# A change to a kernel

A Trainium2 kernel in raw Bass. Each change is traced through the code before it is run; then its result is given, and at the end why.

## The inputs

From the reference program:

~~~python
kernel_name = 'mk_gnn_ffn_d1_gnn_r32_f297f7'
~~~

The reference program's inputs, by name, type and shape:

~~~text
x: float32 [625, 256]
src: int32 [20000]
dst: int32 [20000]
edge_attr_256: float32 [20000, 256]
L0_gnn_W1f: float32 [768, 256]
L0_gnn_b1f: float32 [256]
L0_gnn_W2f: float32 [256, 256]
L0_gnn_b2f: float32 [256]
L0_gnn_W1m: float32 [768, 256]
L0_gnn_b1m: float32 [256]
L0_gnn_W2m: float32 [256, 256]
L0_gnn_b2m: float32 [256]
L0_gnn_g_int: float32 [256]
L0_gnn_beta_int: float32 [256]
L0_gnn_g_bn: float32 [256]
L0_gnn_beta_bn: float32 [256]
L0_ffn_Wg: float32 [256, 8]
L0_ffn_bg: float32 [8]
L0_ffn_bias: float32 [8]
L0_ffn_W1: float32 [8, 256, 512]
L0_ffn_b1: float32 [8, 512]
L0_ffn_W2: float32 [8, 512, 256]
L0_ffn_b2: float32 [8, 256]
~~~

## The kernel

This version passes the check below. Parts that the changes do not touch are left out, as marked.

~~~python
from contextlib import ExitStack
import concourse.bass as bass
from concourse import mybir
F32 = mybir.dt.float32
F32R = mybir.dt.float32r
I32 = mybir.dt.int32
ALU = mybir.AluOpType
ACT = mybir.ActivationFunctionType
AX_X = mybir.AxisListType.X
P = 128
def gnn_moe(nc, x, src, dst, edge_attr, W1f, b1f, W2f, b2f, W1m, b1m, W2m, b2m,
            g_int, beta_int, g_bn, beta_bn, Wg, bg, bias, W1, b1, W2, b2, out):
    N, F = x.shape
    E = edge_attr.shape[0]
    NE, _, H = W1.shape
    TP = 125
    ROWS = ((0, TP // 16 * 16), (TP // 16 * 16, TP))
    NT = N // TP
    T = 4
    TE = P
# ... lines 21 to 25 left out
    KF = F // P
    KH = H // P
    F2 = 2 * F
    C = F2 // P
    EPS = 1e-5
    assert N == NT * TP and 0 < LAST <= 32 and NG % 4 == 0 and F == KF * P and F2 <= 512
    NPAD = N + N % 2
    HALF = [(0, 314), (314, NPAD)]
    PASSES = ((0, 0), (0, 1), (1, 0))
# ... lines 35 to 43 left out
    def spread(v, n):
        return v.rearrange("(a f) -> a f", a=1).broadcast_to((TP, n))
    whole = ExitStack()
    with whole:
        def sb(stack, name, shape, dt=F32, side="left"):
            return stack.enter_context(nc.sbuf_tensor(name, shape, dt, side=side))
        def ps(stack, name, shape, dt=F32):
            return stack.enter_context(nc.psum_tensor(name, shape, dt))
        def sems(stack, *names):
            return [stack.enter_context(nc.semaphore(n)) for n in names]
        x_sb = sb(whole, "x_sb", [TP, NT, F])
        xln = sb(whole, "xln", [TP, NT, F])
        ident = sb(whole, "ident", [P, P])
        ln_stats = sb(whole, "ln_stats", [TP, NT, 6])
# ... lines 58 to 64 stand in the diff
        ea_in = sems(whole, "ea_in0", "ea_in1")
        idx_in, idx_ok = sems(whole, "idx_in", "idx_ok")
        got_dst = sems(whole, *(f"got_dst{b}" for b in range(4)))
        got_src = sems(whole, *(f"got_src{b}" for b in range(4)))
        idx_num = sb(whole, "idx_num", [TE, NG, 2 * T])
        warm = sb(whole, "warm", [TP, 1])
        hv_hi, hv_lo = sems(whole, "hv_hi", "hv_lo")
        zg_stored = sems(whole, "zg_stored0", "zg_stored1")
        hv_stored = sems(whole, "hv_stored0", "hv_stored1")
# ... lines 74 to 76 left out
        hvT_hl = [[sb(msg_mem, f"hvT{b}_{n}", [P, KF, G], F32R, side="right") for n in ("hi", "lo")]
# ... lines 78 to 89 left out
        def load_ea(sp, g, b, short=False):
# ... lines 91 to 99 left out
        with ExitStack() as s:
# ... lines 101 to 113 left out
            (x_in, b_in, w_in2, zeroed, ident_ok, dve_done, std_ok, xln_ok, xT_psum, xT_hi, xT_lo, wab_hi,
             wab_lo0, wab_lo, row_psum, dst_ok, src_ok, ids_clear, ids_float, ids_psum, ids_spread) = sems(
# ... lines 116 to 118 left out
            wab_in = sems(s, "wdst_in", "wsrc_in")
            with nc.Block(no_gpsimd_drain=True) as block:
                @block.sync
                def _(sp):
                    for lo, up in ROWS:
                        sp.dma_start(x_sb[lo:up], x_v[lo:up]).then_inc(x_in, 16)
# ... lines 125 to 132 left out
                    for b, v in enumerate((b1f, b1m)):
                        sp.dma_start(b1_bc[:, b * F:(b + 1) * F], spread(v, F)).then_inc(b_in, 16)
                    load_ea(sp, 0, 0)
                    for b, w in enumerate((W1f, W1m)):
                        sp.dma_start(w1raw[:, :, b * F:(b + 1) * F],
                                     w[2 * F:3 * F, :].rearrange("(k p) n -> p k n", p=P)).then_inc(w_in2, 16)
                    for b, w in enumerate((W2f, W2m)):
                        sp.dma_start(w2raw[:, b * KF:(b + 1) * KF, :],
                                     w.rearrange("(k p) n -> p k n", p=P)).then_inc(w_in2, 16)
                    for t in range(NT):
                        sp.wait_ge(dst_ok, t + 1)
                        for lo, up in ROWS:
                            sp.dma_start(table_dst[t * TP + lo:t * TP + up, :],
                                         rows[0][lo:up, t, :]).then_inc(dst_stored, 16)
                    load_ea(sp, 1, 1)
                    for t in range(NT):
                        sp.wait_ge(src_ok, t + 1)
# ... lines 150 to 156 stand in the diff
                    nc.gpsimd.memset(row_int[:], -1).then_inc(ids_clear, 1)
                    nc.gpsimd.memset(warm[:], 1.0)
                    nc.gpsimd.memset(idx_num[:, NF, :], 0.0).then_inc(zeroed, 1)
                    nc.gpsimd.memset(ident[:], 0.0).then_inc(zeroed, 1)
                    pool.wait_ge(zeroed, 2)
                    nc.gpsimd.affine_select(out=ident[:], in_=ident[:], compare_op=ALU.not_equal, fill=1.0,
                                            base=0, pattern=[[-1, P]], channel_multiplier=1).then_inc(ident_ok, 1)
# ... lines 164 to 174 left out
                def _(dve):
                    dve.wait_ge(x_in, 32)
                    for t in range(NT):
                        nc.vector.bn_stats(ln_stats[:, t, :], x_sb[:, t, :]).then_inc(dve_done, 1)
                    for t in range(NT):
                        dve.wait_ge(dve_done, t + 1)
                        nc.vector.bn_aggr(ln_mv[:, t, :], ln_stats[:, t, :]).then_inc(dve_done, 1)
                    dve.wait_ge(dve_done, 2 * NT)
                    nc.vector.tensor_scalar(ln_std[:], ln_mv[:, :, 1], EPS, None, ALU.add).then_inc(dve_done, 1)
                    dve.wait_ge(std_ok, 1)
                    nc.vector.reciprocal(ln_std[:], ln_std[:]).then_inc(dve_done, 1)
                    dve.wait_ge(dve_done, 2 * NT + 2)
                    def normalize(t):
                        nc.vector.tensor_scalar(xln[:, t, :], x_sb[:, t, :], ln_mv[:, t, 0:1], ln_std[:, t:t + 1],
                                                ALU.subtract, ALU.mult).then_inc(xln_ok, 1)
                    def x_lo(t):
                        dve.wait_ge(xT_hi, t + 1)
                        nc.vector.tensor_tensor(xT_hl[1][:, :, t * TP:(t + 1) * TP], p_xT[t % 4],
                                                xT_hl[0][:, :, t * TP:(t + 1) * TP], ALU.subtract).then_inc(xT_lo, 1)
                    def dst_weights_lo(k):
                        dve.wait_ge(wab_hi, 1)
                        nc.vector.tensor_tensor(w1ab_hl[1][:, 0, k], w1ab[:, 0, k], w1ab_hl[0][:, 0, k],
                                                ALU.subtract).then_inc(wab_lo0, 1)
                    def add_bias(t):
                        dve.wait_ge(row_psum, t + 1)
                        nc.vector.tensor_tensor(rows[0][:, t, :], p_row[t % 4], b1_bc[:], ALU.add).then_inc(dst_ok, 1)
# ... lines 201 to 213 left out
                    nc.vector.tensor_tensor(w1ab_hl[1][:, 1], w1ab[:, 1], w1ab_hl[0][:, 1],
                                            ALU.subtract).then_inc(wab_lo, 1)
# ... lines 216 to 533 left out
                    groups(pe, step)
        edge_mem.close()
        agg = sb(whole, "agg", [TP, NT, F])
        raw1 = [sb(whole, f"raw1_{b}", [P, KF, H]) for b in range(2)]
# ... lines 538 to 543 stand in the diff
            sp.dma_start(raw1[b][:], W1[e].rearrange("(k p) n -> p k n", p=P)).then_inc(raw_in[b], 16)
            sp.dma_start(raw2[b][:], W2[e].rearrange("(k p) n -> p k n", p=P)).then_inc(raw_in[b], 16)
        with ExitStack() as s:
            mv = sb(s, "mv", [P, KF, 2])
            tmp = sb(s, "tmp", [P, 4, KF])
            msgT = sb(s, "msgT", [P, KF, G])
            msg = sb(s, "msg", [TE, 2, T, F], F32R)
            onehot = [sb(s, f"onehot{b}", [TE, T, N], F32R) for b in range(2)]
            node_id = sb(s, "node_id", [TE, N])
# ... lines 553 to 557 left out
            (chain, std2_ok, bn_ok, zero_ok, gate_ok, v_psum, msgT_ok, msg_psum,
             msg_hi, msg_lo, onehot_free, summed, agg_ok) = sems(
                s, "chain", "std2_ok", "bn_ok", "zero_ok", "gate_ok", "v_psum", "msgT_ok",
                "msg_psum", "msg_hi", "msg_lo", "onehot_free", "summed", "agg_ok")
            with nc.Block(no_gpsimd_drain=True) as block:
                @block.sync
                def _(sp):
# ... lines 565 to 567 left out
                    with sp.Fori(1, NQUAD) as i:
                        for b in range(4):
                            g = 4 * i + b
                            sp.wait_ge(hv_lo, g - 3)
                            load_hidden(sp, g, b)
                            sp.wait_ge(msgT_ok, KF * (g - 3))
# ... lines 574 to 579 stand in the diff
                                   allow_small_or_imprecise_dtypes=True).then_inc(ids_ok, 1)
                    def step(i, b, first=False, last=False):
                        if not (last and b >= 2):
                            split_hidden(pool, 4 * i + b + 2, (b + 2) % 4)
                        if last and b >= 2:
                            e = b - 2
                            pool.wait_ge(w1e_hi, e + 1)
                            nc.gpsimd.tensor_tensor(w1e[e][1][:], raw1[e][:], w1e[e][0][:],
                                                    ALU.subtract).then_inc(w1e_lo, 1)
                            pool.wait_ge(w2e_hi, e + 1)
                            nc.gpsimd.tensor_tensor(w2e[e][1][:], raw2[e][:], w2e[e][0][:],
                                                    ALU.subtract).then_inc(w2e_lo, 1)
                    groups(pool, step)
                @block.scalar
                def _(act):
                    def sigmoid(i, b):
                        act.wait_ge(gate_in[b], 16 * i + 16)
                        for j in range(KF):
                            nc.scalar.activation(gate[b][:, j, :], gate[b][:, j, :], ACT.Sigmoid,
                                                 bias=tmp[:, 3, j:j + 1],
                                                 scale=tmp[:, 1, j:j + 1]).then_inc(gate_ok, 1)
                    def step(i, b, first=False, last=False):
# ... lines 602 to 612 left out
                        if last:
                            act.wait_ge(raw_in[b // 2], 32)
                            if b % 2 == 0:
                                nc.scalar.copy(w1e[b // 2][0][:], raw1[b // 2][:]).then_inc(w1e_hi, 1)
                            else:
                                nc.scalar.copy(w2e[b // 2][0][:], raw2[b // 2][:]).then_inc(w2e_hi, 1)
                    nc.scalar.activation(warm[:], warm[:], ACT.Sqrt)
                    act.wait_ge(chain, 2)
                    nc.scalar.activation(tmp[:, 0, :], tmp[:, 0, :], ACT.Sqrt).then_inc(std2_ok, 1)
                    act.wait_ge(bn_ok, 1)
                    sigmoid(0, 0)
                    groups(act, step)
                    act.wait_ge(summed, 1)
# ... lines 626 to 632 stand in the diff
                    dve.wait_ge(chain, 1)
                    nc.vector.tensor_scalar(tmp[:, 0, :], mv[:, :, 1], EPS, None, ALU.add).then_inc(chain, 1)
                    nc.vector.tensor_tensor(tmp[:, 2, :], mv[:, :, 0], vecs[:, 2, :], ALU.add).then_inc(chain, 1)
                    dve.wait_ge(chain, 3)
                    nc.vector.tensor_tensor(tmp[:, 2, :], vecs[:, 2, :], tmp[:, 2, :],
                                            ALU.subtract).then_inc(chain, 1)
                    dve.wait_ge(std2_ok, 1)
                    nc.vector.reciprocal(tmp[:, 1, :], tmp[:, 0, :]).then_inc(chain, 1)
                    dve.wait_ge(chain, 5)
                    nc.vector.tensor_tensor(tmp[:, 1, :], tmp[:, 1, :], vecs[:, 0, :], ALU.mult).then_inc(chain, 1)
                    dve.wait_ge(chain, 6)
                    nc.vector.tensor_tensor(tmp[:, 3, :], tmp[:, 2, :], tmp[:, 1, :], ALU.mult).then_inc(chain, 1)
                    dve.wait_ge(chain, 7)
                    nc.vector.tensor_tensor(tmp[:, 3, :], tmp[:, 3, :], vecs[:, 1, :], ALU.add).then_inc(bn_ok, 1)
# ... lines 647 to 650 left out
                    def message(j, g, b, w=G):
                        dve.wait_ge(v_psum, KF * g + j + 1)
                        dve.wait_ge(gate_ok, KF * g + j + 1)
                        nc.vector.scalar_tensor_tensor(out=msgT[:, j, 0:w], in0=p_v[j][:, 0:w],
                                                       scalar=vecs[:, 3, j:j + 1], in1=gate[b][:, j, 0:w],
                                                       op0=ALU.add, op1=ALU.mult).then_inc(msgT_ok, 1)
# ... lines 657 to 665 left out
                    def step(i, b, first=False, last=False):
                        g = 4 * i + b
                        rows, nt = (LAST, 1) if last and b == 3 else (TE, T)
                        for j in range(KF):
                            dve.wait_ge(msg_hi, KF * g + j + 1)
                            nc.vector.tensor_tensor(msg[0:rows, 1, 0:nt, j * P:(j + 1) * P], p_msg[j][0:rows, 0:nt],
                                                    msg[0:rows, 0, 0:nt, j * P:(j + 1) * P],
                                                    ALU.subtract).then_inc(msg_lo, 1)
# ... lines 674 to 689 left out
                    nc.vector.tensor_copy(agg[:, 2:4, :], p_agg[1][:]).then_inc(agg_ok, 1)
                    nc.vector.tensor_copy(agg[:, 4, :], p_agg[2][:, 0, :]).then_inc(agg_ok, 1)
                @block.tensor
                def _(pe):
# ... lines 694 to 704 left out
                    def step(i, b, first=False, last=False):
                        g = 4 * i + b
                        for j in range(KF):
                            pe.wait_ge(msgT_ok, KF * g + j + 1)
                            for t, n in tiles(last and b == 3):
                                done = nc.tensor.transpose(p_msg[j][0:n, t, :], msgT[:, j, t * TE:t * TE + n],
                                                           ident[:])
                            done.then_inc(msg_psum, 1)
# ... lines 713 to 725 left out
                    for bank in p_agg:
                        nc.tensor.matmul(bank[:], zeros_r[:, 0:TP], zeros_r[:], start=True, stop=False)
                    pe.wait_ge(active_in, 16)
                    groups(pe, step)
                    for bank in p_agg:
                        last = nc.tensor.matmul(bank[:], zeros_r[:, 0:TP], zeros_r[:], start=False, stop=True)
                    last.then_inc(summed, 1)
        msg_mem.close()
        with ExitStack() as s:
            NH = 2 * KH
            ND = 3
            acc = sb(s, "acc", [TP, NT, F])
            weight = sb(s, "weight", [TP, NT, NE])
# ... lines 739 to 753 stand in the diff
            wT = sb(s, "wT", [NE, NT, TP])
            b1e = [sb(s, f"b1e{b}", [P, KH]) for b in range(2)]
            hid = [sb(s, f"hid{b}", [P, 314]) for b in range(4)]
            hT_hl = [[sb(s, f"hT{b}_{n}", [P, KH, NPAD], F32R) for n in ("hi", "lo")] for b in range(2)]
            p_h = [ps(s, f"p_h{b}", [P, 512]) for b in range(4)]
            p_y01 = [ps(s, f"p_y{b}", [P, 512]) for b in range(2)]
# ... lines 760 to 795 stand in the diff
                            sp.wait_ge(w1e_lo, e - 1)
                            sp.dma_start(raw1[b][:], W1[e].rearrange("(k p) n -> p k n", p=P)).then_inc(
                                raw_in[b], 16)
# ... lines 799 to 801 left out
                    for t in range(NT):
                        sp.wait_ge(y_added, NT * NE - NT + t + 1)
                        for lo, up in ROWS:
                            sp.dma_start(out_v[lo:up, t, :], acc[lo:up, t, :]).then_inc(out_in, 16)
# ... lines 806 to 826 stand in the diff
                        nc.gpsimd.tensor_tensor(xnT[:, :, cols], xnT_hl[0][:, :, cols], xnT_hl[1][:, :, cols],
                                                ALU.add).then_inc(xnT_ok, 1)
# ... lines 829 to 864 stand in the diff
                        act.wait_ge(h_psum, NH * (e - 1))
                        nc.scalar.copy(w1e[b][0][:], raw1[b][:]).then_inc(w1e_hi, 1)
                        nc.scalar.copy(b1e[b][:], b1T[:, bass.ds(e * KH, KH)]).then_inc(bias_ok, 1)
                    def split2(i, b):
                        act.wait_ge(y_psum, NT * (2 * i + b - 1))
                        nc.scalar.copy(w2e[b][0][:], raw2[b][:]).then_inc(w2e_hi, 1)
                    hidden(0, 0, first=True, start=True)
                    nc.scalar.activation(warm[:], warm[:], ACT.Exp)
                    hidden(0, 1, pieces=range(2), first=True)
                    act.wait_ge(log_ok, 1)
                    nc.scalar.activation(expd, diff, ACT.Exp).then_inc(exp_ok, 1)
                    hidden(0, 1, pieces=range(2, KH), first=True)
# ... lines 877 to 890 left out
                def _(dve):
                    done = [0]
                    def then(ins):
# ... lines 894 to 957 stand in the diff
                                                ALU.subtract).then_inc(w1e_lo, 1)
                    def split2(i, b):
                        dve.wait_ge(w2e_hi, 2 * i + b + 1)
                        nc.vector.tensor_tensor(w2e[b][1][:], raw2[b][:], w2e[b][0][:],
                                                ALU.subtract).then_inc(w2e_lo, 1)
                    def add(i, b, tiles=range(NT), first=False):
                        e = 2 * i + b
                        for t in tiles:
                            dve.wait_ge(y_psum, NT * e + t + 1)
                            if not first:
                                dve.wait_ge(y_added, NT * e - NT + t + 1)
                            nc.vector.scalar_tensor_tensor(out=acc[:, t, :], in0=p_y[(b + t) % 2],
                                                           scalar=weight[:, t, bass.ds(e, 1)],
                                                           in1=x_sb[:, t, :] if first else acc[:, t, :],
                                                           op0=ALU.mult, op1=ALU.add).then_inc(y_added, 1)
                    def pick(table, top, number, chosen):
                        then(nc.vector.tensor_reduce(top, table, AX_X, ALU.max))
                        then(nc.vector.tensor_tensor(pen, table, over_experts(top), ALU.is_lt))
                        then(nc.vector.scalar_tensor_tensor(out=pen, in0=pen, scalar=float(NE), in1=expert_id[:],
                                                            op0=ALU.mult, op1=ALU.add))
# ... lines 978 to 986 stand in the diff
                    then(nc.vector.scalar_tensor_tensor(out=rest, in0=pick1, scalar=-3.0e38, in1=logit,
                                                        op0=ALU.mult, op1=ALU.add))
                    pick(rest, top2, id2, pick2)
                    nc.vector.tensor_tensor(diff, top2, top1, ALU.subtract).then_inc(log_ok, 1)
                    hidden_lo(0, 1, range(KH - 1))
                    dve.wait_ge(exp_ok, 1)
                    then(nc.vector.tensor_scalar(w1st, expd, 1.0, None, ALU.add))
                    then(nc.vector.reciprocal(w1st, w1st))
                    then(nc.vector.tensor_tensor(w2nd, expd, w1st, ALU.mult))
                    then(nc.vector.tensor_tensor(pick1, pick1, over_experts(w1st), ALU.mult))
                    then(nc.vector.tensor_tensor(pick2, pick2, over_experts(w2nd), ALU.mult))
                    nc.vector.tensor_tensor(weight[:], pick1, pick2, ALU.add).then_inc(weight_ok, 1)
                    hidden_lo(0, 1, range(KH - 1, KH))
                    dve.wait_ge(weight_ok, 1)
# ... lines 1001 to 1003 left out
                    dve.wait_ge(wT_psum, 1)
                    nc.vector.tensor_copy(wT[:, 0:4, :], p_a[0:NE, 0:4 * TP].rearrange(
                        "e (t n) -> e t n", t=4)).then_inc(wT_ok, 1)
                    nc.vector.tensor_copy(wT[:, 4, :], p_b[0:NE, 0:TP]).then_inc(wT_ok, 1)
# ... lines 1008 to 1023 left out
                    hidden_lo(NE // 2 - 1, 1)
                    add(NE // 2 - 1, 0, early)
                    split2(NE // 2 - 1, 1)
                    add(NE // 2 - 1, 0, late)
                    before = NT * (NE - 1)
                    for t in range(NT):
                        dve.wait_ge(b2_psum, 1 + (t + 1) // 5)
                        dve.wait_ge(y_added, before)
                        bank = b2_bank[t // 2][0:TP, (t % 2) * F:(t % 2 + 1) * F]
                        nc.vector.tensor_tensor(acc[:, t, :], bank, acc[:, t, :], ALU.add).then_inc(b2_ok, 1)
                    dve.wait_ge(b2_ok, NT)
# ... lines 1035 to 1051 stand in the diff
                            last = nc.tensor.transpose(p_xnT[t][:, k, :], xln[:, t, k * P:(k + 1) * P],
                                                       ident[0:TP, 0:TP])
                        last.then_inc(xnT_psum, 1)
# ... lines 1055 to 1073 stand in the diff
                        pe.wait_ge(h_split, NH * e + NH)
                        for t in range(NT):
                            if not (first and t < 2):
                                pe.wait_ge(y_added, NT * e + t - 1)
                            q = 0
                            for k in range(KH):
                                for wp, dp in PASSES:
                                    last = nc.tensor.matmul(p_y[(b + t) % 2],
                                                            hT_hl[b][dp][:, k, t * TP:(t + 1) * TP],
                                                            w2e[b][wp][:, k, :], start=q == 0,
# ... lines 1084 to 1091 stand in the diff
                        for k in range(KF):
                            last = nc.tensor.matmul(p_log[:, t, :], xnT[:, k, t * TP:(t + 1) * TP], wg_sb[:, k, :],
                                                    start=k == 0, stop=k == KF - 1)
                    last.then_inc(log_psum, 1)
                    first_product(0, 1)
                    second_product(0, 0, first=True)
                    pe.wait_ge(weight_ok, 1)
                    pe.wait_ge(b1T_ok, 1)
                    for t in range(NT):
                        to = p_a[0:NE, t * TP:(t + 1) * TP] if t < 4 else p_b[0:NE, 0:TP]
                        last = nc.tensor.transpose(to, weight[:, t, :], ident[0:TP, 0:TP])
                    last.then_inc(wT_psum, 1)
# ... lines 1104 to 1108 left out
                    pe.wait_ge(wT_ok, 2)
                    for t in range(NT):
                        if t == 4:
                            pe.wait_ge(h_split, NH * NE)
                        bank = b2_bank[t // 2][0:TP, (t % 2) * F:(t % 2 + 1) * F]
# ... lines 1114 to 1136 left out
~~~

## The check

Each version is built for the chip and then run in the instruction-level simulator with its race detector on. The run must end, and the outputs must be finite and agree with the reference within bounds. A version can fail by a data race, a semaphore race, a deadlock, NaN or inf, wrong values, a read of memory that it has not written, or a refusal by the build. The simulator fills memory that was never written with NaN and refuses most reads of bytes that still belong to an earlier tile.

## Change 1, to the kernel above

~~~diff
--- before.py
+++ after.py
@@ -58,7 +58,7 @@
         ln_mv = sb(whole, "ln_mv", [TP, NT, 2])
         ln_std = sb(whole, "ln_std", [TP, NT])
         gate_stats = sb(whole, "gate_stats", [P, KF, NG * 6])
-        vecs = sb(whole, "vecs", [P, 4, KF])
+        vecs = sb(whole, "vecs", [P, 6, KF])
         dst_stored, src_stored, v_in, w1_split, w2_split = sems(
             whole, "dst_stored", "src_stored", "v_in", "w1_split", "w2_split")
         w2v_hl = [sb(whole, f"w2v_{n}", [P, KF, F], F32R) for n in ("hi", "lo")]
@@ -150,7 +150,7 @@
                         for lo, up in ROWS:
                             sp.dma_start(table_src[t * TP + lo:t * TP + up, :],
                                          rows[1][lo:up, t, :]).then_inc(src_stored, 16)
-                    for n, v in enumerate((g_int, beta_int, b2f, b2m)):
+                    for n, v in enumerate((g_int, beta_int, b2f, b2m, g_bn, beta_bn)):
                         sp.dma_start(vecs[:, n, :], column(v), allow_slow_non_contiguous=True).then_inc(v_in, 16)
                 @block.gpsimd
                 def _(pool):
@@ -538,6 +538,11 @@
         raw2 = [sb(whole, f"raw2_{b}", [P, KH, F]) for b in range(2)]
         w1e = [[sb(whole, f"w1e{b}_{n}", [P, KF, H], F32R) for n in ("hi", "lo")] for b in range(2)]
         w2e = [[sb(whole, f"w2e{b}_{n}", [P, KH, F], F32R) for n in ("hi", "lo")] for b in range(2)]
+        gate_b = sb(whole, "gate_b", [TP, 2, NE])
+        wg_sb = sb(whole, "wg_sb", [P, KF, NE])
+        b1_sb = sb(whole, "b1_sb", [NE * KH, P])
+        b2_sb = sb(whole, "b2_sb", [NE, F])
+        (n_in,) = sems(whole, "n_in")
         raw_in = sems(whole, "raw_in0", "raw_in1")
         w1e_hi, w1e_lo, w2e_hi, w2e_lo = sems(whole, "w1e_hi", "w1e_lo", "w2e_hi", "w2e_lo")
         def load_expert(sp, e, b):
@@ -574,6 +579,11 @@
                             load_gates(sp, g, b)
                     for b in range(2):
                         load_expert(sp, b, b)
+                    for n, v in enumerate((bg, bias)):
+                        sp.dma_start(gate_b[:, n, :], spread(v, NE)).then_inc(n_in, 16)
+                    sp.dma_start(wg_sb[:], Wg.rearrange("(k p) e -> p k e", p=P)).then_inc(n_in, 16)
+                    sp.dma_start(b1_sb[:], b1.rearrange("e (m p) -> (e m) p", p=P)).then_inc(n_in, 16)
+                    sp.dma_start(b2_sb[:], b2).then_inc(n_in, 16)
                 @block.gpsimd
                 def _(pool):
                     nc.gpsimd.iota(node_id[:], pattern=[[1, N]], base=0, channel_multiplier=0,
@@ -626,7 +636,7 @@
                     nc.scalar.copy(agg[:, 0:2, :], p_agg[0][:]).then_inc(agg_ok, 1)
                 @block.vector
                 def _(dve):
-                    dve.wait_ge(v_in, 64)
+                    dve.wait_ge(v_in, 96)
                     for j in range(KF):
                         last = nc.vector.bn_aggr(mv[:, j, :], gate_stats[:, j, :])
                     last.then_inc(chain, 1)
@@ -739,15 +749,11 @@
             xnT = sb(s, "xnT", [P, KF, NPAD])
             xnT_hl = [sb(s, f"xnT_{n}", [P, KF, NPAD], F32R) for n in ("hi", "lo")]
             b1T = sb(s, "b1T", [P, NE * KH])
-            ones = sb(s, "ones", [TP, TP])
-            bn_rows = sb(s, "bn_rows", [TP, 2, F])
-            gate_b = sb(s, "gate_b", [TP, 2, NE])
             dev = sb(s, "dev", [TP, NT, F])
-            sq = sb(s, "sq", [TP, NT, F])
-            rs = sb(s, "rs", [TP, F])
-            wg_sb = sb(s, "wg_sb", [P, KF, NE])
-            b1_sb = sb(s, "b1_sb", [NE * KH, P])
-            b2_sb = sb(s, "b2_sb", [NE, F])
+            st_rows = sb(s, "st_rows", [TP, 2, F])
+            bn_st = sb(s, "bn_st", [P, KF, 12])
+            bn_mv = sb(s, "bn_mv", [P, KF, 2])
+            bn_col = sb(s, "bn_col", [P, 5, KF])
             expert_id = sb(s, "expert_id", [TP, NT, NE])
             rt = sb(s, "rt", [TP, 5, NT, NE])
             rs1 = sb(s, "rs1", [TP, 8, NT])
@@ -760,36 +766,36 @@
             p_y = [bank[0:TP, 0:F] for bank in p_y01]
             p_a = ps(s, "p_a", [P, 512])
             p_b = ps(s, "p_b", [P, 512])
-            p_sum, p_var = p_h[0][0:TP, 0:F], p_h[1][0:TP, 0:F]
+            p_aggT = [[p_h[k][:, 0:4 * TP], p_h[2][:, k * TP:(k + 1) * TP]] for k in range(KF)]
+            p_st = p_h[3][0:TP, 0:2 * F]
             p_xnT = [bank[:, 0:KF * TP].rearrange("p (k n) -> p k n", k=KF)
-                     for bank in (p_h[2], p_h[3], p_y01[0], p_y01[1], p_b)]
+                     for bank in (p_h[0], p_h[1], p_h[2], p_b, p_y01[0])]
+            p_b1T = p_y01[1][:, 0:NE * KH]
             b2_bank = (p_a, p_b, p_h[0])
             p_log = p_b[0:TP, 0:NT * NE].rearrange("p (t e) -> p t e", t=NT)
-            (n_in, ids2_ok, ones_ok, chain2, pre_add, dev_ok, sum_psum, sq_ok, var_psum, std3_ok, std4_ok,
-             x1_ok, xn_ok, xnT_psum, xnT_hi, xnT_lo, log_psum, log_ok, exp_ok, weight_ok, wT_psum, wT_ok,
+            (ids2_ok, chain2, aggT_psum, bn_done, var_ok, std3_ok, scale_ok, shift_ok, st_psum, st_copied,
+             scaled, shifted, pool_norm, joined, eps_ok, std4_ok, x1_ok, ln_done, xn_ok, xnT_psum, xnT_hi, xnT_lo, log_psum, log_ok, exp_ok, weight_ok, wT_psum, wT_ok,
              b1_psum, b1T_ok, b2_psum, b2_ok, pad_ok, h_psum, hid_ok, h_split, y_psum, y_added, out_in,
-             bias_ok, xnT_ok, rs_ok, norm_ok) = sems(
-                s, "n_in", "ids2_ok", "ones_ok", "chain2", "pre_add", "dev_ok", "sum_psum", "sq_ok", "var_psum",
-                "std3_ok", "std4_ok", "x1_ok", "xn_ok", "xnT_psum", "xnT_hi_s", "xnT_lo_s", "log_psum",
+             bias_ok, xnT_ok) = sems(
+                s, "ids2_ok", "chain2", "aggT_psum", "bn_done", "var_ok", "std3_ok", "scale_ok", "shift_ok",
+                "st_psum", "st_copied", "scaled", "shifted", "pool_norm", "joined", "eps_ok", "std4_ok", "x1_ok",
+                "ln_done", "xn_ok", "xnT_psum", "xnT_hi_s", "xnT_lo_s", "log_psum",
                 "log_ok", "exp_ok", "weight_ok", "wT_psum", "wT_ok", "b1_psum", "b1T_ok", "b2_psum",
                 "b2_ok", "pad_ok", "h_psum", "hid_ok", "h_split", "y_psum", "y_added", "out_in", "bias_ok",
-                "xnT_ok", "rs_ok", "norm_ok")
+                "xnT_ok")
             logit, pick1, pick2, pen, rest = (rt[:, n] for n in range(5))
             top1, top2, diff, expd, id1, id2, w1st, w2nd = (rs1[:, n, :] for n in range(8))
             def over_experts(v):
                 return v.rearrange("p (t a) -> p t a", a=1).broadcast_to((TP, NT, NE))
             def over_nodes(v):
                 return v.rearrange("p (a e) -> p a e", a=1).broadcast_to((TP, NT, NE))
+            def parts(pieces, halves_first=False):
+                if halves_first:
+                    return [(q * KH + m, m, lo, up) for q, (lo, up) in enumerate(HALF) for m in pieces]
+                return [(2 * m + q, m, lo, up) for m in pieces for q, (lo, up) in enumerate(HALF)]
             with nc.Block(no_gpsimd_drain=True) as block:
                 @block.sync
                 def _(sp):
-                    for n, v in enumerate((g_bn, beta_bn)):
-                        sp.dma_start(bn_rows[:, n, :], spread(v, F)).then_inc(n_in, 16)
-                    for n, v in enumerate((bg, bias)):
-                        sp.dma_start(gate_b[:, n, :], spread(v, NE)).then_inc(n_in, 16)
-                    sp.dma_start(wg_sb[:], Wg.rearrange("(k p) e -> p k e", p=P)).then_inc(n_in, 16)
-                    sp.dma_start(b1_sb[:], b1.rearrange("e (m p) -> (e m) p", p=P)).then_inc(n_in, 16)
-                    sp.dma_start(b2_sb[:], b2).then_inc(n_in, 16)
                     with sp.Fori(1, NE // 2) as i:
                         for b in range(2):
                             e = 2 * i + b
@@ -806,21 +812,20 @@
                     sp.wait_ge(out_in, 32 * NT)
                 @block.gpsimd
                 def _(pool):
-                    pool.wait_ge(n_in, 16 * 7)
-                    for t in range(NT):
-                        nc.gpsimd.tensor_tensor(xln[:, t, :], xln[:, t, :], bn_rows[:, 1, :],
-                                                ALU.add).then_inc(pre_add, 1)
                     nc.gpsimd.iota(expert_id[:], pattern=[[0, NT], [1, NE]], base=0, channel_multiplier=0,
                                    allow_small_or_imprecise_dtypes=True).then_inc(ids2_ok, 1)
-                    pool.wait_ge(dev_ok, NT)
-                    pool.wait_ge(sq_ok, NT)
-                    pool.wait_ge(pre_add, NT)
-                    pool.wait_ge(rs_ok, 1)
+                    pool.wait_ge(st_copied, 1)
+                    nc.gpsimd.tensor_tensor(xln[:, ND - 1, :], xln[:, ND - 1, :], st_rows[:, 1, :],
+                                            ALU.add).then_inc(pool_norm, 1)
                     for t in range(ND, NT):
-                        nc.gpsimd.tensor_tensor(dev[:, t, :], dev[:, t, :], rs[:], ALU.mult).then_inc(norm_ok, 1)
-                    for t in range(ND, NT):
-                        pool.wait_ge(norm_ok, t - ND + 1)
-                        nc.gpsimd.tensor_tensor(dev[:, t, :], dev[:, t, :], xln[:, t, :], ALU.add).then_inc(norm_ok, 1)
+                        n = 1 + 3 * (t - ND)
+                        nc.gpsimd.tensor_tensor(dev[:, t, :], agg[:, t, :], st_rows[:, 0, :],
+                                                ALU.mult).then_inc(pool_norm, 1)
+                        nc.gpsimd.tensor_tensor(xln[:, t, :], xln[:, t, :], st_rows[:, 1, :],
+                                                ALU.add).then_inc(pool_norm, 1)
+                        pool.wait_ge(pool_norm, n + 2)
+                        nc.gpsimd.tensor_tensor(dev[:, t, :], dev[:, t, :], xln[:, t, :],
+                                                ALU.add).then_inc(pool_norm, 1)
                     for t in range(NT):
                         cols = slice(t * TP, (t + 1) * TP)
                         pool.wait_ge(xnT_lo, t + 1)
@@ -829,36 +834,36 @@
                 @block.scalar
                 def _(act):
                     nc.scalar.activation(warm[:], warm[:], ACT.Sqrt)
-                    for t in range(NT):
-                        act.wait_ge(dev_ok, t + 1)
-                        nc.scalar.activation(sq[:, t, :], dev[:, t, :], ACT.Square).then_inc(sq_ok, 1)
-                    act.wait_ge(chain2, 1)
-                    nc.scalar.activation(rs[:], rs[:], ACT.Sqrt).then_inc(std3_ok, 1)
-                    act.wait_ge(std4_ok, 1)
-                    nc.scalar.activation(ln_std[:], ln_std[:], ACT.Sqrt).then_inc(std4_ok, 1)
+                    act.wait_ge(var_ok, 1)
+                    nc.scalar.activation(bn_col[:, 1, :], bn_col[:, 0, :], ACT.Sqrt).then_inc(std3_ok, 1)
+                    act.wait_ge(b1_psum, 1)
+                    nc.scalar.copy(b1T[:], p_b1T).then_inc(b1T_ok, 1)
                     act.wait_ge(pad_ok, 2)
                     nc.scalar.copy(xnT_hl[0][:, :, N:NPAD], xnT[:, :, N:NPAD]).then_inc(pad_ok, 1)
+                    act.wait_ge(st_psum, 2)
+                    nc.scalar.copy(st_rows[:].rearrange("p a f -> p (a f)"), p_st).then_inc(st_copied, 1)
+                    for n, (lo, up) in enumerate(((0, ND), (ND, NT))):
+                        act.wait_ge(eps_ok, n + 1)
+                        nc.scalar.activation(ln_std[:, lo:up], ln_std[:, lo:up], ACT.Sqrt).then_inc(std4_ok, 1)
+                        for t in range(lo, up):
+                            act.wait_ge(xnT_psum, t + 1)
+                            nc.scalar.copy(xnT_hl[0][:, :, t * TP:(t + 1) * TP], p_xnT[t]).then_inc(xnT_hi, 1)
                     act.wait_ge(b1T_ok, 1)
-                    for t in range(NT):
-                        act.wait_ge(xnT_psum, t + 1)
-                        nc.scalar.copy(xnT_hl[0][:, :, t * TP:(t + 1) * TP], p_xnT[t]).then_inc(xnT_hi, 1)
                     for b in range(2):
                         nc.scalar.copy(b1e[b][:], b1T[:, b * KH:(b + 1) * KH]).then_inc(bias_ok, 1)
                     def hidden(i, b, pieces=range(KH), first=False, start=False):
                         e = 2 * i + b
                         act.wait_ge(bias_ok, e + 1)
-                        for m in pieces:
-                            for q, (lo, up) in enumerate(HALF):
-                                n = 2 * m + q
-                                act.wait_ge(h_psum, NH * e + n + 1)
-                                if not (start and n < 4):
-                                    act.wait_ge(h_split, NH * e + n - 3)
-                                if not first:
-                                    act.wait_ge(y_psum, NT * (e - 1))
-                                nc.scalar.activation(hT_hl[b][0][:, m, lo:up], p_h[n % 4][:, 0:up - lo], ACT.Relu,
-                                                     bias=b1e[b][:, m:m + 1])
-                                nc.scalar.activation(hid[n % 4][:, 0:up - lo], p_h[n % 4][:, 0:up - lo], ACT.Relu,
-                                                     bias=b1e[b][:, m:m + 1]).then_inc(hid_ok, 1)
+                        for n, m, lo, up in parts(pieces, start):
+                            act.wait_ge(h_psum, NH * e + n + 1)
+                            if not (start and n < 4):
+                                act.wait_ge(h_split, NH * e + n - 3)
+                            if not first:
+                                act.wait_ge(y_psum, NT * (e - 1))
+                            nc.scalar.activation(hT_hl[b][0][:, m, lo:up], p_h[n % 4][:, 0:up - lo], ACT.Relu,
+                                                 bias=b1e[b][:, m:m + 1])
+                            nc.scalar.activation(hid[n % 4][:, 0:up - lo], p_h[n % 4][:, 0:up - lo], ACT.Relu,
+                                                 bias=b1e[b][:, m:m + 1]).then_inc(hid_ok, 1)
                     def split1(i, b):
                         e = 2 * i + b
                         act.wait_ge(raw_in[b], 32 * i + 32)
@@ -894,64 +899,84 @@
                         done[0] += 1
                         ins.then_inc(chain2, 1)
                         dve.wait_ge(chain2, done[0])
-                    nc.vector.memset(ones[:], 1.0).then_inc(ones_ok, 1)
                     nc.vector.memset(xnT[:, :, N:NPAD], 0.0).then_inc(pad_ok, 1)
                     dve.wait_ge(pad_ok, 1)
                     nc.vector.tensor_copy(xnT_hl[1][:, :, N:NPAD], xnT[:, :, N:NPAD]).then_inc(pad_ok, 1)
-                    dve.wait_ge(sum_psum, 1)
-                    for t in range(NT):
-                        nc.vector.scalar_tensor_tensor(out=dev[:, t, :], in0=p_sum, scalar=-1.0 / N,
-                                                       in1=agg[:, t, :], op0=ALU.mult, op1=ALU.add).then_inc(dev_ok, 1)
-                    dve.wait_ge(var_psum, 1)
-                    then(nc.vector.tensor_scalar(rs[:], p_var, 1.0 / N, EPS, ALU.mult, ALU.add))
+                    for k in range(KF):
+                        dve.wait_ge(aggT_psum, k + 1)
+                        nc.vector.bn_stats(bn_st[:, k, 0:6], p_aggT[k][0]).then_inc(bn_done, 1)
+                    for k in range(KF):
+                        dve.wait_ge(aggT_psum, KF + k + 1)
+                        nc.vector.bn_stats(bn_st[:, k, 6:12], p_aggT[k][1]).then_inc(bn_done, 1)
+                    for k in range(KF):
+                        dve.wait_ge(bn_done, KF + k + 1)
+                        nc.vector.bn_aggr(bn_mv[:, k, :], bn_st[:, k, :]).then_inc(bn_done, 1)
+                    dve.wait_ge(bn_done, 3 * KF)
+                    nc.vector.tensor_scalar(bn_col[:, 0, :], bn_mv[:, :, 1], EPS, None, ALU.add).then_inc(var_ok, 1)
                     dve.wait_ge(std3_ok, 1)
-                    then(nc.vector.reciprocal(rs[:], rs[:]))
-                    dve.wait_ge(n_in, 16 * 7)
-                    then(nc.vector.tensor_tensor(rs[:], rs[:], bn_rows[:, 0, :], ALU.mult))
-                    dve.sem_inc(rs_ok, 1)
-                    base = done[0]
-                    dve.wait_ge(dev_ok, NT)
-                    dve.wait_ge(sq_ok, NT)
-                    for t in range(ND):
-                        nc.vector.tensor_tensor(dev[:, t, :], dev[:, t, :], rs[:], ALU.mult).then_inc(chain2, 1)
-                    for t in range(ND):
-                        dve.wait_ge(chain2, base + t + 1)
-                        dve.wait_ge(pre_add, t + 1)
-                        nc.vector.tensor_tensor(dev[:, t, :], dev[:, t, :], xln[:, t, :], ALU.add).then_inc(chain2, 1)
-                    for t in range(NT):
-                        if t < ND:
-                            dve.wait_ge(chain2, base + ND + t + 1)
-                        else:
-                            dve.wait_ge(norm_ok, 2 * (NT - ND) - NT + t + 1)
+                    then(nc.vector.reciprocal(bn_col[:, 2, :], bn_col[:, 1, :]))
+                    nc.vector.tensor_tensor(bn_col[:, 2, :], bn_col[:, 2, :], vecs[:, 4, :],
+                                            ALU.mult).then_inc(scale_ok, 1)
+                    dve.wait_ge(scale_ok, 1)
+                    then(nc.vector.tensor_tensor(bn_col[:, 3, :], bn_mv[:, :, 0], bn_col[:, 2, :], ALU.mult))
+                    nc.vector.tensor_tensor(bn_col[:, 4, :], vecs[:, 5, :], bn_col[:, 3, :],
+                                            ALU.subtract).then_inc(shift_ok, 1)
+                    def normalize_sum(t):
                         nc.vector.scalar_tensor_tensor(out=x_sb[:, t, :], in0=dev[:, t, :], scalar=0.0,
                                                        in1=x_sb[:, t, :], op0=ALU.max, op1=ALU.add).then_inc(x1_ok, 1)
-                    for t in range(NT):
-                        dve.wait_ge(x1_ok, t + 1)
-                        nc.vector.bn_stats(ln_stats[:, t, :], x_sb[:, t, :]).then_inc(chain2, 1)
-                    for t in range(NT):
-                        dve.wait_ge(chain2, base + 2 * ND + t + 1)
-                        nc.vector.bn_aggr(ln_mv[:, t, :], ln_stats[:, t, :]).then_inc(chain2, 1)
-                    dve.wait_ge(chain2, base + 2 * ND + 2 * NT)
-                    done[0] = base + 2 * ND + 2 * NT
-                    nc.vector.tensor_scalar(ln_std[:], ln_mv[:, :, 1], EPS, None, ALU.add).then_inc(std4_ok, 1)
-                    dve.wait_ge(std4_ok, 2)
-                    then(nc.vector.reciprocal(ln_std[:], ln_std[:]))
-                    for t in range(NT):
-                        nc.vector.tensor_scalar(xln[:, t, :], x_sb[:, t, :], ln_mv[:, t, 0:1], ln_std[:, t:t + 1],
-                                                ALU.subtract, ALU.mult).then_inc(xn_ok, 1)
-                    dve.wait_ge(b1_psum, 1)
-                    nc.vector.tensor_copy(b1T[:], p_a[:, 0:NE * KH]).then_inc(b1T_ok, 1)
-                    for t in range(NT):
-                        dve.wait_ge(xnT_hi, t + 1)
-                        nc.vector.tensor_tensor(xnT_hl[1][:, :, t * TP:(t + 1) * TP], p_xnT[t],
-                                                xnT_hl[0][:, :, t * TP:(t + 1) * TP], ALU.subtract).then_inc(xnT_lo, 1)
-                    def hidden_lo(i, b, pieces=range(KH)):
-                        for m in pieces:
-                            for q, (lo, up) in enumerate(HALF):
-                                n = 2 * m + q
-                                dve.wait_ge(hid_ok, NH * (2 * i + b) + n + 1)
-                                nc.vector.tensor_tensor(hT_hl[b][1][:, m, lo:up], hid[n % 4][:, 0:up - lo],
-                                                        hT_hl[b][0][:, m, lo:up], ALU.subtract).then_inc(h_split, 1)
+                    def ln_statistics(lo, up):
+                        for t in range(lo, up):
+                            dve.wait_ge(x1_ok, t + 1)
+                            nc.vector.bn_stats(ln_stats[:, t, :], x_sb[:, t, :]).then_inc(ln_done, 1)
+                        for t in range(lo, up):
+                            dve.wait_ge(ln_done, lo + t + 1)
+                            nc.vector.bn_aggr(ln_mv[:, t, :], ln_stats[:, t, :]).then_inc(ln_done, 1)
+                        dve.wait_ge(ln_done, 2 * up)
+                        nc.vector.tensor_scalar(ln_std[:, lo:up], ln_mv[:, lo:up, 1], EPS, None,
+                                                ALU.add).then_inc(eps_ok, 1)
+                    def ln_apply(lo, up, half):
+                        dve.wait_ge(std4_ok, half + 1)
+                        then(nc.vector.reciprocal(ln_std[:, lo:up], ln_std[:, lo:up]))
+                        for t in range(lo, up):
+                            nc.vector.tensor_scalar(xln[:, t, :], x_sb[:, t, :], ln_mv[:, t, 0:1], ln_std[:, t:t + 1],
+                                                    ALU.subtract, ALU.mult).then_inc(xn_ok, 1)
+                    def ln_lo(lo, up):
+                        for t in range(lo, up):
+                            dve.wait_ge(xnT_hi, t + 1)
+                            nc.vector.tensor_tensor(xnT_hl[1][:, :, t * TP:(t + 1) * TP], p_xnT[t],
+                                                    xnT_hl[0][:, :, t * TP:(t + 1) * TP],
+                                                    ALU.subtract).then_inc(xnT_lo, 1)
+                    dve.wait_ge(st_psum, 1)
+                    for t in range(ND):
+                        nc.vector.tensor_tensor(dev[:, t, :], agg[:, t, :], p_st[:, 0:F], ALU.mult).then_inc(scaled, 1)
+                    dve.wait_ge(st_psum, 2)
+                    for t in range(ND - 1):
+                        nc.vector.tensor_tensor(xln[:, t, :], xln[:, t, :], p_st[:, F:2 * F],
+                                                ALU.add).then_inc(shifted, 1)
+                    for t in range(ND):
+                        dve.wait_ge(scaled, t + 1)
+                        if t < ND - 1:
+                            dve.wait_ge(shifted, t + 1)
+                        else:
+                            dve.wait_ge(pool_norm, 1)
+                        nc.vector.tensor_tensor(dev[:, t, :], dev[:, t, :], xln[:, t, :], ALU.add).then_inc(joined, 1)
+                    for t in range(ND):
+                        dve.wait_ge(joined, t + 1)
+                        normalize_sum(t)
+                    ln_statistics(0, ND)
+                    ln_apply(0, ND, 0)
+                    for t in range(ND, NT):
+                        dve.wait_ge(pool_norm, 1 + 3 * (t - ND + 1))
+                        normalize_sum(t)
+                    ln_lo(0, ND)
+                    ln_statistics(ND, NT)
+                    ln_apply(ND, NT, 1)
+                    ln_lo(ND, NT)
+                    def hidden_lo(i, b, pieces=range(KH), start=False):
+                        for n, m, lo, up in parts(pieces, start):
+                            dve.wait_ge(hid_ok, NH * (2 * i + b) + n + 1)
+                            nc.vector.tensor_tensor(hT_hl[b][1][:, m, lo:up], hid[n % 4][:, 0:up - lo],
+                                                    hT_hl[b][0][:, m, lo:up], ALU.subtract).then_inc(h_split, 1)
                     def split1(i, b):
                         dve.wait_ge(w1e_hi, 2 * i + b + 1)
                         nc.vector.tensor_tensor(w1e[b][1][:], raw1[b][:], w1e[b][0][:],
@@ -978,9 +1003,10 @@
                         then(nc.vector.tensor_reduce(number, pen, AX_X, ALU.min))
                         then(nc.vector.tensor_tensor(chosen, expert_id[:], over_experts(number), ALU.is_equal))
                     early, late = range(2), range(2, NT)
-                    hidden_lo(0, 0)
+                    hidden_lo(0, 0, start=True)
                     dve.wait_ge(log_psum, 1)
                     dve.wait_ge(ids2_ok, 1)
+                    dve.wait_ge(n_in, 16 * 5)
                     then(nc.vector.tensor_tensor(logit, p_log, over_nodes(gate_b[:, 0, :]), ALU.add))
                     then(nc.vector.tensor_tensor(logit, logit, over_nodes(gate_b[:, 1, :]), ALU.add))
                     pick(logit, top1, id1, pick1)
@@ -1035,17 +1061,22 @@
                     add(NE // 2 - 1, 1)
                 @block.tensor
                 def _(pe):
-                    pe.wait_ge(ones_ok, 1)
-                    for t in range(NT):
-                        last = nc.tensor.matmul(p_sum, ones[:], agg[:, t, :], start=t == 0, stop=t == NT - 1)
-                    last.then_inc(sum_psum, 1)
-                    pe.wait_ge(n_in, 16 * 7)
-                    nc.tensor.transpose(p_a[:, 0:NE * KH], b1_sb[:], ident[0:NE * KH, 0:NE * KH]).then_inc(
-                        b1_psum, 1)
-                    for t in range(NT):
-                        pe.wait_ge(sq_ok, t + 1)
-                        last = nc.tensor.matmul(p_var, ones[:], sq[:, t, :], start=t == 0, stop=t == NT - 1)
-                    last.then_inc(var_psum, 1)
+                    for k in range(KF):
+                        for t in range(4):
+                            last = nc.tensor.transpose(p_aggT[k][0][:, t * TP:(t + 1) * TP],
+                                                       agg[:, t, k * P:(k + 1) * P], ident[0:TP, 0:TP])
+                        last.then_inc(aggT_psum, 1)
+                    for k in range(KF):
+                        nc.tensor.transpose(p_aggT[k][1], agg[:, 4, k * P:(k + 1) * P],
+                                            ident[0:TP, 0:TP]).then_inc(aggT_psum, 1)
+                    pe.wait_ge(n_in, 16 * 5)
+                    nc.tensor.transpose(p_b1T, b1_sb[:], ident[0:NE * KH, 0:NE * KH]).then_inc(b1_psum, 1)
+                    for n, ready in enumerate((scale_ok, shift_ok)):
+                        pe.wait_ge(ready, 1)
+                        for k in range(KF):
+                            last = nc.tensor.transpose(p_st[:, n * F + k * P:n * F + (k + 1) * P],
+                                                       bn_col[:, 2 * n + 2, k:k + 1].broadcast_to((P, TP)), ident[:])
+                        last.then_inc(st_psum, 1)
                     for t in range(NT):
                         pe.wait_ge(xn_ok, t + 1)
                         for k in range(KF):
@@ -1055,19 +1086,20 @@
                     def first_product(i, b, first=False):
                         e = 2 * i + b
                         pe.wait_ge(w1e_lo, e + 1)
-                        for m in range(KH):
-                            for h, (lo, up) in enumerate(HALF):
-                                n = 2 * m + h
-                                if not (first and n < 4):
-                                    pe.wait_ge(hid_ok, NH * e + n - 3)
-                                q = 0
-                                for k in range(KF):
-                                    for wp, dp in PASSES:
-                                        last = nc.tensor.matmul(p_h[n % 4][:, 0:up - lo],
-                                                                w1e[b][wp][:, k, m * P:(m + 1) * P],
-                                                                xnT_hl[dp][:, k, lo:up], start=q == 0, stop=q == 5)
-                                        q += 1
-                                last.then_inc(h_psum, 1)
+                        for n, m, lo, up in parts(range(KH), first):
+                            if first and n == KH:
+                                pe.wait_ge(xnT_lo, NT)
+                                pe.wait_ge(pad_ok, 3)
+                            if not (first and n < 4):
+                                pe.wait_ge(hid_ok, NH * e + n - 3)
+                            q = 0
+                            for k in range(KF):
+                                for wp, dp in PASSES:
+                                    last = nc.tensor.matmul(p_h[n % 4][:, 0:up - lo],
+                                                            w1e[b][wp][:, k, m * P:(m + 1) * P],
+                                                            xnT_hl[dp][:, k, lo:up], start=q == 0, stop=q == 5)
+                                    q += 1
+                            last.then_inc(h_psum, 1)
                     def second_product(i, b, first=False):
                         e = 2 * i + b
                         pe.wait_ge(w2e_lo, e + 1)
@@ -1084,8 +1116,7 @@
                                                             stop=q == 3 * KH - 1)
                                     q += 1
                             last.then_inc(y_psum, 1)
-                    pe.wait_ge(xnT_lo, NT)
-                    pe.wait_ge(pad_ok, 3)
+                    pe.wait_ge(xnT_lo, ND)
                     first_product(0, 0, first=True)
                     pe.wait_ge(xnT_ok, NT)
                     for t in range(NT):
~~~

### Trace

1. Hunks in order.
 - `vecs` grows to 6 columns. The first block loads `g_bn, beta_bn` into columns 4 and 5, and `v_in` now ends at 96.
 - `gate_b`, `wg_sb`, `b1_sb`, `b2_sb` and `n_in` move to `whole`. Their five DMAs move to the end of the message block's sync queue.
 - `ones, bn_rows, sq, rs` go. `st_rows, bn_st, bn_mv, bn_col` come.
 - PSUM views change: `p_aggT` in `p_h[0..2]`, `p_st` in `p_h[3]`, `p_xnT` in `p_h[0..2]`, `p_b`, `p_y01[0]`, and `p_b1T` in `p_y01[1]`.
 - New semaphores and the helper `parts` appear.
 - Pool, ACT, DVE and PE take a new batch-norm path, a layer norm split at `ND` = 3, and a halves-first order for the first product.

2. DMAs and counts. Six `vecs` DMAs of 16 give 96, matching `dve.wait_ge(v_in, 96)`. `bg`, `bias`, `Wg`, `b1` and `b2` give 80. PE's `n_in, 16 * 5` stands before the `b1_sb` read and DVE's before `gate_b`; both ask for the full total, so a partial count cannot satisfy them. `wg_sb` is read by PE after its own wait. The `b2_sb` reader is in left-out lines, later on PE. Growth is a few KiB at most and the total cannot be formed.

3. Sizes. `HALF` ends at `NPAD`, whose printed first bound 314 with five tiles of 125 gives N = 625 and NPAD = 626. `F2 <= 512` allows KF = 1 or 2; the agg copies `p_agg[0]` into two tiles of F and the final `b2_bank` packs two F per bank, so F = 256 and KF = 2 fit. `p_aggT[k][0]` is 500 fp32 columns, within 512. `p_aggT[k][1]` is 125 columns at offset 125k of `p_h[2]`. `p_st` is 512 columns, the whole of one bank.

4. Batch statistics. PE raises `aggT_psum` to 1 and 2 for the 500-column pieces, then to 3 and 4 for the 125-column ones. DVE's waits are 1, 2, 3, 4. `bn_done` goes 1..4; the aggregations wait for 3 and 4, then 6. Each `bn_st[:, k, :]` is fully written by then. But is the read at `aggT_psum` = 3 separated from PE's transpose for k = 1? Both use `p_h[2]`, the same bank and partitions, at different columns. No wait orders them: DVE needs 3 only, and PE does not wait for DVE. In time DVE probably arrives late, after two 500-column `bn_stats`. The pair is unordered but may not overlap.

5. Scale and shift. `var_ok` leads ACT's Sqrt, `std3_ok` leads the reciprocal, and `then` orders it before the multiply by `vecs[:, 4, :]`. `scale_ok` is waited before `bn_col[:, 3, :]`; `then` precedes the subtraction giving column 4, `shift_ok`. PE's loop takes `2 * n + 2` = 2 and then 4. The transpose operand is `[P, TP]` by a zero free step and the output is `[TP, P]`; partitions come from dim 0, so that form is consistent.

6. The broadcast bank. PE: after `scale_ok`, two transposes into `p_st[:, 0:256]`, `st_psum` = 1; after `shift_ok`, two into `p_st[:, 256:512]`, `st_psum` = 2. DVE: issues the `shift_ok` instruction, then
 `dve.wait_ge(st_psum, 1)` and three `tensor_tensor(dev[:, t, :], agg[:, t, :], p_st[:, 0:F], ALU.mult)`.
 Does anything keep PE's second pair away from these three reads? PE's only wait is `shift_ok` ≥ 1, raised before the reads. DVE's wait for 2 stands after them. So DVE reads bank `p_h[3]` while PE writes it, on the same partitions 0-124. The columns are disjoint, but the Trainium skill's PSUM page says that two engines on one bank and quadrant collide whether or not the bytes overlap, that the hardware does not arbitrate, and that guarding must be by bank.

7. Is the overlap real in time? The scale transposes can start at `scale_ok`, while DVE still has two dependent operations before `shift_ok`. So `st_psum` = 1 is likely already met when DVE reaches its wait. The three 256-column reads then start together with PE's shift transposes, both released by the end of the same DVE instruction. Overlap is the ordinary schedule here.

8. A second pair on that bank. At `st_psum` ≥ 2, ACT copies all of `p_st` into `st_rows` while DVE reads `p_st[:, F:2 * F]` for `xln[:, 0]` and `xln[:, 1]`. No wait orders ACT and DVE. The same page counts reads against reads as a collision.

9. Pool. `pool_norm` runs 1 for `xln[:, 2]`; for t = 3, n = 1 gives 2, 3, the wait 3, then 4; for t = 4, n = 4 gives 5, 6, the wait 6, then 7. DVE waits 1, then 4, then 7. Each value has one producer engine. The counts agree.

10. Layer norm. First half: `ln_done` 1..3, aggregations wait t + 1, then 6. Second half with lo = 3: statistics make 7 and 8, aggregations wait 7 and 8, then 10. `eps_ok` 1, 2 and `std4_ok` 1, 2 pair with the halves. ACT's waits for `xnT_psum` 1..3 come before its second `eps_ok`; DVE runs `ln_lo(0, ND)` before `ln_statistics(ND, NT)`, and PE needs `xn_ok` 3 only by then. No cycle forms.

11. Bank reuse. `p_xnT[0..2]` overwrite `p_aggT` banks after `xn_ok`, which follows the statistics on DVE. The first product takes `p_h[0..2]` after `xnT_lo` ≥ 3, which follows ACT's and DVE's reads. `p_h[3]` is free, since `xn_ok` for t ≥ 3 follows `pool_norm` and hence `st_copied`. `p_b1T` is copied by ACT before `hidden`, and the second product waits for `h_split`.

12. Halves-first order. Columns 0:314 need tiles 0..2, ready at `xnT_lo` ≥ 3. At n = KH PE waits for all five tiles and `pad_ok` 3, which ACT raises early. `hidden(0, 0, start=True)`, `hidden_lo(0, 0, start=True)` and `first_product(0, 0, first=True)` use the same sequence. These agree.

13. Weighing. Values, counts and progress hold. What remains is bank sharing without order: PE against DVE on `p_h[3]` (released together, so met on the ordinary schedule), ACT against DVE on it just after, and PE against DVE on `p_h[2]`, earlier but dependent on timing. No bytes overlap in these pairs, so a detector that looks at bytes alone would let them through; that is the doubt. The check names data races and the chip forbids the overlap, so the forecast is a data race by PSUM bank conflict.

Verdict before the run: it fails with a data race (chance of passing: 40 in 100).

### Result

The version failed with a data race.

~~~text
PsumBankConflict: PSUM bank conflict (core 0): DVE READ(p_h2) and the earlier PE WRITE(p_h2) both use PSUM bank 2, partitions 0-31, and nothing orders them: the earlier instruction is PE instruction #3616 and engine DVE is only synchronized with PE instructions through #3615.
Prior Instruction I-5646 :  PE Matmult out=[dt.float32@p_h2_set+125:[[512, 128], [1, 125]]] in=[dt.float32@ident_set:[[128, 125], [1, 125]], dt.float32@agg_set+1152:[[1280, 125], [1, 128]]] start_tensor_calc=True stop_tensor_calc=True is_transpose=True tile_size=(128, 128) tile_position=(0, 0)  update:S[aggT_psum]++1
Current Instruction I-5131 : DVE BNStats wait:S[aggT_psum]>=3 out=[dt.float32@bn_st_set+6:[[24, 128], [1, 6]]] in=[dt.float32@p_h2_set:[[512, 128], [1, 125]]]  update:S[bn_done]++1
Prior Instruction Traceback:
  File 
~~~

## Trying a fix

Step 4 found it: DVE's `bn_stats` on `p_h2` at `aggT_psum` 3 is ordered through PE #3615, not #3616. DVE must wait for `2 * KF`. Steps 6 and 8 give the same slip on `p_h[3]`; waiting for `st_copied` there orders both PE and ACT before DVE.

~~~diff
--- before.py
+++ after.py
@@ -907,5 +907,5 @@
                         nc.vector.bn_stats(bn_st[:, k, 0:6], p_aggT[k][0]).then_inc(bn_done, 1)
                     for k in range(KF):
-                        dve.wait_ge(aggT_psum, KF + k + 1)
+                        dve.wait_ge(aggT_psum, 2 * KF)
                         nc.vector.bn_stats(bn_st[:, k, 6:12], p_aggT[k][1]).then_inc(bn_done, 1)
                     for k in range(KF):
@@ -947,8 +947,7 @@
                                                     xnT_hl[0][:, :, t * TP:(t + 1) * TP],
                                                     ALU.subtract).then_inc(xnT_lo, 1)
-                    dve.wait_ge(st_psum, 1)
+                    dve.wait_ge(st_copied, 1)
                     for t in range(ND):
                         nc.vector.tensor_tensor(dev[:, t, :], agg[:, t, :], p_st[:, 0:F], ALU.mult).then_inc(scaled, 1)
-                    dve.wait_ge(st_psum, 2)
                     for t in range(ND - 1):
                         nc.vector.tensor_tensor(xln[:, t, :], xln[:, t, :], p_st[:, F:2 * F],
~~~

All PE writes to `p_h2` now precede DVE's reads. On `p_h[3]`, `st_copied` follows ACT's copy, which follows `st_psum` 2. No cycle forms: ACT needs `b1_psum`, `pad_ok` 2 and `st_psum` 2, all reachable without DVE's `p_st` reads. Space is unchanged. The remaining risk is a later fault hidden by this early stop, such as in the split layer norm or a left-out line; passing is likely. Chance of passing: 77 in 100.

The patched version passed the check.

The run confirms the three edits together, in the simulator and not on a chip; no edit was run alone. They cure the fault but give up overlap: DVE's scale products now wait for PE's shift transposes and ACT's copy. With the scale and shift rows in separate banks the scale products need not wait for the shift transposes, but if ACT's copy reads those same banks it would still have to be ordered against DVE's reads of each bank. The forecast's "All PE writes to `p_h2` now precede DVE's reads" is false: `p_xnT[2]` and the first product write that bank afterwards, ordered behind the statistics by `xn_ok`. What holds is that the transposes into `p_aggT` precede DVE's `bn_stats` on that bank.

## Why change 1 failed

The rule that decides is that of the Trainium skill's PSUM page: an engine's access is kept apart from another's by bank and quadrant, not by address, so disjoint columns of one bank give no protection.

Before the change, `p_sum` and `p_var` lay in `p_h[0]` and `p_h[1]`, and `sum_psum` and `var_psum` were each raised only after the last matmul of their own sum.

A chip is exposed too: the page reports a PE write against a VectorE read at disjoint columns raising `PSUM_COLLISION`, with wrong reads. Whether these two overlap in time was not run.

The trace in hindsight. The forecast was right. Step 4 found the reported pair, with the right counts, but treated it as a matter of timing. Step 13 put `p_h[3]` first for meeting "on the ordinary schedule", while the run stopped at `p_h[2]`, on the missing order alone. Its doubt about a detector "that looks at bytes alone" is settled: the check goes by bank and partitions. Its "No bytes overlap in these pairs" is false for ACT against DVE: ACT copies all of `p_st` and DVE reads `p_st[:, F:2 * F]`, so they share columns 256-511, though both only read. Step 8 also leaves out that ACT's copy is just as unordered against DVE's three reads of `p_st[:, 0:F]`. The unordered pairs of steps 6 and 8 on `p_h[3]` are borne out by the code, but no run shows them as faults; the patched version orders them before any run could.

To carry over. When a change packs several PE results into one PSUM bank and signals them one by one, check that every two accesses by different engines to the same bank and quadrant, reads against reads included, are ordered one way or the other, disjoint columns or not.
